# A change to a kernel

A Trainium2 kernel in raw Bass. Each change is traced through the code before it is run; then its result is given, and at the end why.

## The inputs

The reference program's inputs, by name, type and shape:

~~~text
x: float32 [6250, 256]
src: int32 [100000]
dst: int32 [100000]
L0_gnn_W: float32 [4, 64, 256]
L0_gnn_att: float32 [4, 128]
L0_mix_Wqkv: float32 [256, 768]
L0_mix_Wout: float32 [256, 256]
L0_mix_gamma: float32 [256]
L0_ffn_W_gat: float32 [256, 16]
L0_ffn_att_src: float32 [4, 4]
L0_ffn_att_dst: float32 [4, 4]
L0_ffn_b_gat: float32 [16]
L0_ffn_ln_gamma: float32 [16]
L0_ffn_ln_beta: float32 [16]
L0_ffn_W1: float32 [4, 256, 512]
L0_ffn_b1: float32 [4, 512]
L0_ffn_W2: float32 [4, 512, 256]
L0_ffn_b2: float32 [4, 256]
L0_ffn_edge_index: int32 [2, 131072]
~~~

## The kernel

This version passes the check below. Parts that the changes do not touch are left out, as marked.

~~~python
from contextlib import ExitStack
import concourse.bass as bass
from concourse import mybir
P = 128
N = 6250
NT = (N + P - 1) // P
NPAD = NT * P
LAST = N - (NT - 1) * P
D = 256
H = 4
EPS = 1e-5
NEG = -1.0e30
# ... lines 13 to 34 left out
        self.name, self.edges, self.width, self.chunk, self.cols, self.slope = name, edges, width, chunk, cols, slope
# ... lines 36 to 42 left out
FFN = Graph("ffn", 131072, 1024, 32, 16, 0.2, 32, 2, 1)
# ... lines 44 to 68 left out
    return sum(picked(FFN, k) for k in range(c))
# ... lines 70 to 75 left out
class Kernel:
# ... lines 77 to 81 left out
    def sb(self, stack, name, shape, dt=F32):
        return stack.enter_context(self.nc.sbuf_tensor(f"{self.part}_{name}", list(shape), dt))
    def several(self, stack, name, *shapes):
        sizes = [1] * len(shapes)
        for n, shape in enumerate(shapes):
            for d in shape[1:]:
                sizes[n] *= d
        whole, at, views = self.sb(stack, name, [P, sum(sizes)]), 0, []
        for shape, size in zip(shapes, sizes):
            view = whole[0:shape[0], at:at + size]
            if len(shape) == 3:
                view = view.rearrange("p (a b) -> p a b", b=shape[2])
            elif len(shape) == 4:
                view = view.rearrange("p (a b c) -> p a b c", b=shape[2], c=shape[3])
            views.append(view)
            at += size
        return views
    def ps(self, stack, name, shape, dt=F32):
        return stack.enter_context(self.nc.psum_tensor(f"{self.part}_{name}", list(shape), dt))
    def sem(self, stack, name):
        sem = self.nc.alloc_semaphore(f"{self.part}_{name}")
        if stack not in self.sems:
            self.sems[stack] = []
            stack.callback(self.clear_sems, stack)
        self.sems[stack].append(sem)
        return sem
# ... lines 108 to 125 left out
        self.seg_at = {g.name: self.sb(keep, f"seg_at_{g.name}", [P, NT + 1], I32) for g in (GNN, FFN)}
        self.end_at = {g.name: self.sb(keep, f"end_at_{g.name}", [P, NT], I32) for g in (GNN, FFN)}
# ... lines 128 to 130 left out
        self.edge_src = {"ffn": self.sb(keep, "src_ffn", [P, FFN.width], I32)}
# ... lines 132 to 138 left out
        self.seg_dram = {g.name: self.dram(f"seg_{g.name}", [P * g.width, 1 + H]) for g in (GNN, FFN)}
        self.state_dram = {g.name: self.dram(f"state_{g.name}", [P * g.width + 1, g.state]) for g in (GNN, FFN)}
# ... lines 141 to 174 left out
    def search_parts(self, g, stack):
        S, B = g.width // g.sample, g.sample
        assert S == B
        name = f"search_{g.name}"
        (bound, row, found, blk, base, nxt, valid, t1, t2) = self.several(stack, name, *([[P, NS]] * 9))
        (here, above, rise) = self.several(stack, f"{name}_samples", *([[P, S]] * 3))
# ... lines 181 to 192 left out
        class Steps:
            placed, next_taken = places_ready, taken
# ... lines 195 to 246 left out
            def pool_blocks(pool, few, tiles):
                bound = pool.to_reg(P * S - 1)
                pool.wait_ge(at_block_ready, 1)
                for t in tiles:
                    pool.indirect_dma_start(out=few[:, t, :], out_offset=None, in_=self.block_dram[g.name][:, :],
                                            in_offset=bass.IndirectOffsetOnAxis(ap=at_block[:, t:t + 1], axis=0),
                                            bounds_check=bound, oob_is_err=False).then_inc(blocks_in, 16)
# ... lines 254 to 285 left out
    def kv_parts(self, stack):
# ... lines 287 to 294 left out
        class Steps:
            def dve_ones(dve):
                for s in range(VS):
                    ins = dve.memset(columns(s)[:, :, P:P + 1], 1.0)
# ... lines 299 to 335 left out
    def staging_parts(self, stack):
        HALF = GNN.chunk // 2
# ... lines 338 to 340 left out
        class Steps:
            def pool_half(pool, j):
# ... lines 343 to 345 left out
                for t in range(HALF):
                    column = STAGED[j // 2] * GNN.chunk + s * HALF + t
                    pool.indirect_dma_start(
                        out=rows[:, s, t, :], out_offset=None, in_=self.row_dram["gnn"][:, :],
                        in_offset=bass.IndirectOffsetOnAxis(ap=self.edge_src["gnn"][:, column:column + 1], axis=0)).then_inc(rows_in[s], 16)
# ... lines 351 to 358 left out
    def sort_parts(self, stack):
        io = self.io
        W, HALF = FFN.width, FFN.width // 2
# ... lines 362 to 368 left out
        tp = self.ps(stack, "sort_tp", [P, 2, HALF])
        placed, loaded, ready, turned, back, sorted_ready, tables_out = \
            (self.sem(stack, f"sort_{n}") for n in ("placed", "loaded", "ready", "turned", "back", "sorted_ready", "tables_out"))
# ... lines 372 to 383 left out
        at, _ = turned_buffers()
        class Steps:
# ... lines 386 to 402 left out
            def dve_stages(dve):
# ... lines 404 to 455 left out
                for k in range(ROW_BITS + 1, top + 1):
# ... lines 457 to 465 left out
                    for bit in bits_here:
                        if bit == bits_here[0] or bit == 0:
                            for h in range(2):
                                if bit == bits_here[0]:
                                    dve.wait_ge(back, (n - 1) * 2 + h + 1)
                                ins = compare(now, half(h), 1 << bit)
# ... lines 472 to 498 left out
                dve.tensor_scalar(by_place(self.edge_src["ffn"][:, 0:W]), in_order, KEY_SRC, DST_MAX,
                                  ALU.logical_shift_right, ALU.bitwise_and)
# ... lines 501 to 504 left out
                dve.tensor_copy(self.row_first["ffn"][:, :], sorted_keys[:, 0:1])
# ... lines 506 to 515 left out
    def project(self, kv, kv_done, parts, later, staging):
        nc, io = self.nc, self.io
        ident = self.ident
        X, xt = self.X, self.xt_all
        full = GNN.edges // GNN.width
        LOADS, ZS = NT // 7, 8
        with ExitStack() as here:
            dst_i, edges = self.sb(here, "dst_i", [P, GNN.width], I32), self.sb(here, "sorted_dst", [P, GNN.width])
            few = self.sb(here, "few_dst", [P, GNN.width // GNN.sample])
            nothing = self.sb(here, "nothing", [P, FFN.width * (1 + H) // 4])
# ... lines 526 to 541 left out
            find, found_few = self.search_parts(GNN, here), self.search_few(GNN)
            tp, pz = self.ps(here, "tp", [P, 2, 512]), self.ps(here, "pz", [P, 2, 512])
# ... lines 544 to 574 left out
            def _(sp):
                sort.sp_load(sp)
                sp.wait_ge(padded, 1)
                sp.dma_start(dst_i[0:full, :], io["dst"][0:full * GNN.width].rearrange("(p w) -> p w", w=GNN.width)).then_inc(dst_in, 16)
# ... lines 579 to 587 left out
                sp.dma_start(X[0:LAST, NT - 1, :], io["x"][(NT - 1) * P:N, :]).then_inc(x_in[LOADS - 1], 16)
# ... lines 589 to 621 left out
            def _(pool):
# ... lines 623 to 625 left out
                pool.dma_start(dst_i[full:full + 1, 0:GNN.edges - full * GNN.width],
                               io["dst"][full * GNN.width:GNN.edges].rearrange("(p w) -> p w", p=1)).then_inc(dst_tail_in, 16)
                pool.dma_start(self.wqkv[:, :, :], io["L0_mix_Wqkv"].rearrange("(k p) c -> p k c", p=P)).then_inc(wqkv_in, 16)
                pool.wait_ge(padded, 3)
                pool.dma_start(self.edge_src["gnn"][full:full + 1, 0:GNN.edges - full * GNN.width],
                               io["src"][full * GNN.width:GNN.edges].rearrange("(p w) -> p w", p=1)).then_inc(src_tail_in, 16)
                pool.dma_start(self.edge_src["gnn"][0:full, 0:GNN.width],
                               io["src"][0:full * GNN.width].rearrange("(p w) -> p w", w=GNN.width)).then_inc(src_in, 16)
# ... lines 634 to 636 left out
                pool.wait_ge(find.placed, 1)
                self.scatter_starts(GNN, pool, starts_out, lambda t: pool.wait_ge(z_evac, t + 1))
# ... lines 639 to 650 left out
            def _(pe):
# ... lines 652 to 660 left out
                pe.wait_ge(w_ready, 1)
# ... lines 662 to 677 left out
                for what, n in plan():
# ... lines 679 to 682 left out
                    elif what == "kv":
                        if n == 0:
                            pe.wait_ge(find.next_taken, 1)
# ... lines 686 to 692 left out
            def _(act):
                def root(g):
                    act.wait_ge(stats_made, g + 1)
                    act.activation(std[:, g * 7:(g + 1) * 7], mv[:, g * 7:(g + 1) * 7, 1], ACT.Sqrt, bias=eps[:, 0:1]).then_inc(root_made, 1)
# ... lines 697 to 701 left out
                def copy_turned(t):
                    act.wait_ge(turned, t + 1)
                    act.activation(xt[:, t, :, :].rearrange("p k n -> p (k n)"), tp[:, t % 2, 0:D], ACT.Copy).then_inc(xt_ready, 1)
                def copy_z(t):
# ... lines 706 to 709 left out
                    act.activation(self.ed["gnn"][:, t, :], pz[:, t % 2, D + H:D + 2 * H], ACT.Copy).then_inc(z_evac, 1)
# ... lines 711 to 722 left out
                for k in range(2):
                    act.activation(wz[:, k, 0:D], pz[:, k, 0:D], ACT.Copy)
                    ins = act.activation(wz[:, k, D:D + 2 * H], tp[:, k, 0:2 * H], ACT.Copy)
                ins.then_inc(w_ready, 1)
# ... lines 727 to 745 left out
            def _(dve):
                dve.memset(dst_i[:, :], DST_MAX).then_inc(padded, 1)
                dve.memset(att[:, :, :], 0.0).then_inc(att_clear, 1)
                dve.memset(X[P - 32:P, NT - 1, :], 0.0).then_inc(padded, 1)
# ... lines 750 to 766 left out
                def norm(g):
# ... lines 768 to 771 left out
                    dve.scalar_tensor_tensor(shift[:, at], mv[:, at, 0], -1.0, rstd[:, at], ALU.mult, ALU.mult).then_inc(norm_ready, 1)
# ... lines 773 to 807 left out
    def scatter_starts(self, g, pool, scattered, ready):
        bound = pool.to_reg(P * g.width - 1)
        for t in range(NT + 1):
            if t < NT:
                ready(t)
            pool.indirect_dma_start(
                out=self.seg_dram[g.name][:, :],
                out_offset=bass.IndirectOffsetOnAxis(ap=self.seg_at[g.name][:, t:t + 1], axis=0),
                in_=self.start_rows[g.name][:, t, :], in_offset=None, bounds_check=bound, oob_is_err=False) \
                .then_inc(scattered, 16)
        pool.wait_ge(scattered, 16 * (NT + 1))
    def starts_parts(self, g, mine, pa, pb):
        W = g.width
        ident, ones = self.ident, self.ones
        seg_dram = self.seg_dram[g.name]
# ... lines 823 to 841 left out
        seg_loaded, last_ready, spread, chained, turned, ramps, carry_taken = (self.sem(mine, n) for n in names)
# ... lines 843 to 904 left out
    def key_context(self, kv, kv_done, stack, find, context, later, parts, staging):
        nc = self.nc
        ident, ones, K = self.ident, self.ones, self.X
        groups, GT, SLOTS = NT // 7, 4, 2
        loads = (NT + GT - 1) // GT
        with ExitStack() as mine:
# ... lines 911 to 916 left out
            pkv, tp, spread = (self.ps(mine, n, [P, 2, 512]) for n in ("pkv", "tp", "spread"))
            banks = (tp[:, 0, :], tp[:, 1, :], spread[:, 0, :], spread[:, 1, :])
            names = ("km_ready", "k_turned", "k_diag", "k_spread", "shifted", "k_exp", "summed")
            km_ready, k_turned, k_diag, k_spread, shifted, k_exp, summed = (self.sem(mine, n) for n in names)
            v_back = [self.sem(mine, f"v_back{s}") for s in range(SLOTS)]
# ... lines 922 to 989 left out
            def _(dve):
# ... lines 991 to 1006 left out
                for k in range(2):
                    ins = dve.tensor_scalar(kdiag[:, k, :], ident[:, :], kcol[:, k:k + 1], None, ALU.mult)
                ins.then_inc(k_diag, 1)
# ... lines 1010 to 1012 left out
                for g in range(groups):
                    part = K[:, g * 7:(g + 1) * 7, :]
                    dve.tensor_tensor(part, part, kmax[:, :].unsqueeze(1).to_broadcast([P, 7, D]), ALU.subtract).then_inc(shifted, 1)
# ... lines 1016 to 1025 left out
    def gather_parts(self, g, stack, sems):
        class Parts:
            got = self.sb(stack, "got", [P, g.slots, g.chunk, g.row])
            gathered = [self.sem(sems, f"gathered{s}") for s in range(g.slots)]
        return Parts
    def first_gathers(self, pool, parts, c):
        for t in range(GNN.chunk):
            column = c * GNN.chunk + t
            pool.indirect_dma_start(
                out=parts.got[:, c, t, :], out_offset=None, in_=self.row_dram["gnn"][:, :],
                in_offset=bass.IndirectOffsetOnAxis(ap=self.edge_src["gnn"][:, column:column + 1], axis=0)).then_inc(parts.gathered[c], 16)
    def chunk_parts(self, g, stack, fin, finm, parts):
        W, T, C, R, S, K = g.width, g.chunk, g.cols, g.row, g.state, g.per_head
        Q, KQ, SLOTS = g.passes, g.per_head // g.passes, g.slots
        RC = H * KQ
        neg, ed, src = self.neg, self.ed_edge, self.edge_src[g.name]
        got = parts.got
# ... lines 1043 to 1059 left out
        neg_clear, steps_ready, logits_ready, w_ready, r_ready, weighed, scanned, carried, m_taken, rows_ready = \
            (self.sem(stack, n) for n in names)
        gathered = parts.gathered
        last_weighed, staged_back = self.sem(stack, "last_weighed"), self.sem(stack, "staged_back")
        stored = [self.sem(stack, f"stored{s}") for s in range(2)]
# ... lines 1065 to 1075 left out
        class Steps:
            def pool_gather(pool, c, i, u):
# ... lines 1078 to 1081 left out
                for t in range(T - picked(g, c)):
                    column = c * T + t
                    pool.indirect_dma_start(
                        out=got[:, u, t, :], out_offset=None, in_=self.row_dram[g.name][:, :],
                        in_offset=bass.IndirectOffsetOnAxis(ap=src[:, column:column + 1], axis=0)).then_inc(gathered[u], 16)
# ... lines 1087 to 1134 left out
            def act_exps(act, c, u):
# ... lines 1136 to 1139 left out
                if g is GNN:
                    act.activation(weights[:, s, :, :], pm[:, :, :], ACT.Exp).then_inc(w_ready, 1)
                    act.activation(y[:, s, C:C + H, 1:T + 1], pm[:, :, :], ACT.Exp)
                else:
                    act.activation(y[:, s, C:C + H, 1:T + 1], pm[:, :, :], ACT.Exp).then_inc(w_ready, 1)
# ... lines 1145 to 1147 left out
            def dve_weigh(dve, c, u):
                s = u % 2
                w = y[:, s, C:C + H, 1:T + 1]
                dve.wait_ge(w_ready, c + 1)
                if g is FFN:
                    dve.tensor_tensor(y[:, s, 0:C, 1:T + 1].rearrange("p (h k) t -> p t h k", h=H),
                                      got[:, u, :, 0:C].rearrange("p t (h k) -> p t h k", h=H),
                                      w.rearrange("p h t -> p t h").unsqueeze(3).to_broadcast([P, T, H, K]), ALU.mult).then_inc(weighed, 1)
                    dve.drain()
                    return
                for h in range(H - 1):
                    n = by_dve(h)
                    mine = got[:, u, 0:n, h * K:(h + 1) * K]
                    ins = dve.tensor_tensor(of_head(h, s)[:, :, :, 0:n].rearrange("p q k t -> p t q k"),
                                            mine.rearrange("p t (q k) -> p t q k", q=Q),
                                            weights[:, s, h, 0:n].unsqueeze(2).unsqueeze(3).to_broadcast([P, n, Q, KQ]), ALU.mult)
                ins.then_inc(weighed, 1)
            def act_weigh(act, c, u):
                s = u % 2
                act.wait_ge(r_ready, c + 1)
                for h in range(H):
                    for t in range(by_dve(h), T):
                        ins = act.activation(of_head(h, s)[:, :, :, t], got[:, u, t, h * K:(h + 1) * K].rearrange("p (q k) -> p q k", q=Q),
                                             ACT.Copy, scale=y[:, s, C + h, t + 1:t + 2])
                ins.then_inc(last_weighed, 1)
            def dve_scan(dve, c, s):
# ... lines 1174 to 1178 left out
                for q in range(Q):
                    a, b = q * RC, (q + 1) * RC + (H if q == Q - 1 else 0)
                    some = y[:, s, a:b, :].rearrange("p c t -> p (c t)")
                    ins = dve.tensor_tensor_scan(some, r[s][:, 0:b - a, :].rearrange("p c t -> p (c t)"), some, 0.0, ALU.mult, ALU.add)
                ins.then_inc(scanned, 1)
# ... lines 1184 to 1211 left out
    def carry(self, g, fin, finm, nodes=None, find=None):
        nc = self.nc
        C, S, Q, KQ = g.cols, g.state, g.passes, g.per_head // g.passes
        ident, ones, whole_neg, state_dram = self.ident, self.ones, self.whole_neg[g.name], self.state_dram[g.name]
        with ExitStack() as mine:
            groups = [(a, min(a + P, C)) for a in range(0, C, P)] + [(C, C + H)]
# ... lines 1218 to 1236 left out
            (sel_made, diag_ready, spread, max_ready, f_ready, f_turned, fin_ready, fin_turned, run_ready, run_turned,
             ends_clear, ends_in, parts_ready, parts_exp, mended, ends_out) = (self.sem(mine, n) for n in names)
            block = mine.enter_context(nc.Block())
            @block.gpsimd
            def _(pool):
# ... lines 1242 to 1254 left out
                bound = pool.to_reg(P * g.width - 1)
                pool.wait_ge(ends_clear, 1)
                pool.indirect_dma_start(out=ends[:, :], out_offset=None, in_=state_dram[:, :],
                                        in_offset=bass.IndirectOffsetOnAxis(ap=mend_at[:, 0:1], axis=0),
                                        bounds_check=bound, oob_is_err=False).then_inc(ends_in, 16)
# ... lines 1260 to 1265 left out
            def _(pe):
# ... lines 1267 to 1282 left out
                pe.wait_ge(run_ready, len(groups))
# ... lines 1284 to 1291 left out
            def _(dve):
# ... lines 1293 to 1312 left out
                if find is not None:
                    find.dve_base(dve, self.search_few(FFN))
                dve.wait_ge(f_turned, 1)
                dve.tensor_copy(f1c[:, :], pc[:, H:2 * H])
                dve.tensor_copy(table[:, C + H:S], pc[:, 0:H])
                dve.wait_ge(ends_in, 16)
                dve.tensor_copy(parts[:, 0, :], ends[:, C + H:S])
                dve.drain()
                dve.tensor_tensor(ends[:, C + H:S], parts[:, 0, :], table[:, C + H:S], ALU.max)
                dve.drain()
                dve.tensor_tensor(parts[:, 0, :], parts[:, 0, :], ends[:, C + H:S], ALU.subtract)
                dve.tensor_tensor(parts[:, 1, :], table[:, C + H:S], ends[:, C + H:S], ALU.subtract)
# ... lines 1325 to 1328 left out
                for n, (a, b) in enumerate(groups):
# ... lines 1330 to 1345 left out
                if find is not None:
                    find.dve_places(dve, following)
# ... lines 1348 to 1354 left out
    def gnn_edges(self, fin, finm, parts, ctx, find):
# ... lines 1356 to 1360 left out
        with ExitStack() as here:
            edge = self.chunk_parts(GNN, here, fin, finm, parts)
            (wq, wout, cw, ctxt, xt, q, qt, out, mx, sm) = self.several(
# ... lines 1364 to 1374 left out
            pq, pm = self.ps(here, "pq", [P, 512]), self.ps(here, "pm", [P, 512])
            names = ("w_in", "ctx_turned", "ctxt_ready", "cw_made", "cw_ready", "projected", "max_ready", "q_exp",
                     "q_ready", "q_turned", "qt_ready", "mixed", "out_ready", "measured")
            (w_in, ctx_turned, ctxt_ready, cw_made, cw_ready, projected, max_ready, q_exp,
             q_ready, q_turned, qt_ready, mixed, out_ready, measured) = (self.sem(here, n) for n in names)
            xt_in = [self.sem(here, f"xt_in{u}") for u in range(4)]
            mix_out = [self.sem(here, f"mix_out{s}") for s in range(2)]
# ... lines 1382 to 1389 left out
            def each(ap):
                return ap.unsqueeze(2).to_broadcast([P, MIX_HEADS, MIX_DIM])
# ... lines 1392 to 1394 left out
            def _(pool):
# ... lines 1396 to 1399 left out
                find.pool_blocks(pool, self.search_few(FFN), range(NS))
# ... lines 1401 to 1460 left out
            def _(act):
# ... lines 1462 to 1471 left out
                def step(c, b, u, i):
# ... lines 1473 to 1476 left out
                    if has(c, LAG):
# ... lines 1478 to 1481 left out
                        for h in range(MIX_HEADS):
                            d = at(h * MIX_DIM, MIX_DIM)
                            ins = act.activation(q[:, 1 - s, d], pq[:, d], ACT.Exp, bias=mx[:, 1 - s, h:h + 1], scale=1.0,
                                                 accum_out=sm[:, 1 - s, h:h + 1])
                        ins.then_inc(q_exp, 1)
# ... lines 1487 to 1503 left out
            def _(dve):
# ... lines 1505 to 1511 left out
                def q_share(t, s):
                    dve.wait_ge(q_exp, t + 1)
                    dve.reciprocal(sm[:, s, :], sm[:, s, :])
# ... lines 1515 to 1552 left out
    def node_loads(self, stack):
        io, G, X = self.io, 7, self.X
        groups = NT // G
        mix = self.sb(stack, "mix", [P, 2, G, D + 6])
        cleared = self.sem(stack, "cleared")
        x_in = [self.sem(stack, f"x_in{q}") for q in range(groups)]
        rows_in = [self.sem(stack, f"rows_in{s}") for s in range(2)]
        class Steps:
            rows, x_ready, rows_ready = mix, x_in, rows_in
            def sp_rows(sp, q):
                a = q * G
                sp.dma_start(mix[:, q % 2, :, :], self.mix_dram[a * P:(a + G) * P, :].rearrange("(t p) d -> p t d", p=P)) \
                  .then_inc(rows_in[q % 2], 16)
            def sp_first(sp):
                for q in range(groups):
                    a, tiles = q * G, (G if q < groups - 1 else G - 1)
                    if q < 2:
                        Steps.sp_rows(sp, q)
                    sp.dma_start(X[:, a:a + tiles, :], io["x"][a * P:(a + tiles) * P, :].rearrange("(t p) d -> p t d", p=P)) \
                      .then_inc(x_in[q], 16)
                sp.wait_ge(cleared, 1)
                sp.dma_start(X[0:LAST, NT - 1, :], io["x"][(NT - 1) * P:N, :]).then_inc(x_in[groups - 1], 16)
            def dve_clear(dve):
                dve.memset(X[P - 32:P, NT - 1, :], 0.0).then_inc(cleared, 1)
        return Steps
    def nodes_and_rows(self, own, own_m, xt_all, find, nodes):
        nc, io = self.nc, self.io
        g = GNN
        C, S, Q, KQ = g.cols, g.state, g.passes, g.per_head // g.passes
        F = FFN.cols
        G, XN = 7, 8
# ... lines 1584 to 1595 stand in the diff
                [P, 1],
                [P, NT],
                [P, NT, 2],
                [P, G, 6],
                [P, NT, 2],
                [P, NT],
                [P, NT])
            att = self.sb(here, "att", [F, 2 * H])
# ... lines 1604 to 1610 stand in the diff
            names = ("att_clear", "w_loaded", "w_turned", "wt_ready", "w_made", "w_ready", "xn_ready", "turned", "xt_ready",
# ... lines 1612 to 1618 stand in the diff
            def of_group(q):
                return range(q * G, (q + 1) * G)
            @block.sync
            def _(sp):
                sp.dma_start(gamma[:, :], io["L0_mix_gamma"].partition_broadcast(P)).then_inc(gamma_in, 16)
                sp.dma_start(w[:, :, 0:F], io["L0_ffn_W_gat"].rearrange("(k p) c -> p k c", p=P)).then_inc(w_loaded, 16)
                sp.wait_ge(att_clear, 1)
                for side, name in enumerate(("L0_ffn_att_src", "L0_ffn_att_dst")):
                    for h in range(H):
                        sp.dma_start(att[h * EXPERTS:(h + 1) * EXPERTS, side * H + h:side * H + h + 1],
                                     io[name][h, :].rearrange("(e a) -> e a", a=1)).then_inc(w_loaded, 16)
                def store(q):
                    a = q * G
                    sp.wait_ge(evac, a + G)
                    sp.dma_start(self.row_dram["ffn"][a * P:(a + G) * P, :].rearrange("(t p) c -> p t c", p=P),
                                 own[:, a:a + G, 0:FFN.row]).then_inc(stored, 16)
                for q in range(groups):
                    sp.wait_ge(mix_used, q + 1)
                    if q + 2 < groups:
                        nodes.sp_rows(sp, q + 2)
                    sp.dma_start(self.x1_dram[q * G * P:(q + 1) * G * P, :].rearrange("(t p) d -> p t d", p=P),
                                 X[:, q * G:(q + 1) * G, :]).then_inc(x_stored, 16)
                    if q >= 2:
                        store(q - 2)
                sp.wait_ge(w_loaded, 144)
                store(groups - 2)
                store(groups - 1)
                sp.wait_ge(stored, 16 * groups)
                sp.wait_ge(x_stored, 16 * groups)
# ... lines 1648 to 1662 stand in the diff
                for k in range(2):
                    mm = pe.transpose(tp[0:F, k, 0:P], w[:, k, 0:F], ident[:, :])
                mm.then_inc(w_turned, 1)
                pe.wait_ge(wt_ready, 1)
                for k in range(2):
                    mm = pe.matmul(pw[:, k * 2 * H:(k + 1) * 2 * H], wt[:, k, :], att[:, :], start=True, stop=True)
                mm.then_inc(w_made, 1)
                pe.wait_ge(w_ready, 1)
                def turn(t):
                    pe.wait_ge(xn_ready, t + 1)
                    if t >= 2:
                        pe.wait_ge(xt_ready, t - 1)
                    for k in range(2):
                        mm = pe.transpose(tp[:, t % 2, k * P:(k + 1) * P], xn[:, t % XN, k * P:(k + 1) * P], ident[:, :])
                    mm.then_inc(turned, 1)
                def products(t):
                    pe.wait_ge(xt_ready, t + 1)
                    if t >= 2:
                        pe.wait_ge(evac, t - 1)
                    for k in range(2):
                        mm = pe.matmul(pz[:, t % 2, 0:F + 2 * H], xt_all[:, k, cols(t)], w[:, k, :], start=(k == 0), stop=(k == 1))
                    mm.then_inc(projected, 1)
                for q in range(groups):
                    turn(q * G)
                    for t in of_group(q):
# ... lines 1688 to 1691 left out
            def _(act):
                act.wait_ge(eps_set, 1)
                def root(q):
                    at = slice(q * G, (q + 1) * G)
                    act.wait_ge(measured, q + 1)
                    act.activation(std[:, at], mv[:, at, 1], ACT.Sqrt, bias=eps[:, 0:1]).then_inc(root_made, 1)
                def level(q):
# ... lines 1699 to 1701 left out
                    for t in of_group(q):
                        ins = act.activation(mix[:, s, t % G, 0:D], mix[:, s, t % G, 0:D], ACT.Identity, bias=shift[:, t:t + 1], scale=scale[:, t:t + 1])
                    ins.then_inc(levelled, 1)
                def root_of_rows(q):
                    at = slice(q * G, (q + 1) * G)
                    act.wait_ge(vars_ready, q + 1)
                    act.activation(std_new[:, at], mv_new[:, at, 1], ACT.Sqrt, bias=eps[:, 0:1]).then_inc(root_new, 1)
                def copy_turned(t):
                    act.wait_ge(turned, t + 1)
                    act.activation(xt_all[:, :, cols(t)], tp[:, t % 2, 0:D].rearrange("p (k n) -> p k n", k=2), ACT.Copy).then_inc(xt_ready, 1)
                def copy_products(t):
                    act.wait_ge(projected, t + 1)
                    act.activation(own[:, t, :], pz[:, t % 2, 0:F + 2 * H], ACT.Copy)
                    act.activation(self.ed["ffn"][:, t, :], pz[:, t % 2, F + H:F + 2 * H], ACT.Copy).then_inc(evac, 1)
                def copies(q):
                    copy_turned(q * G)
                    for t in of_group(q):
# ... lines 1719 to 1723 left out
                for k in range(2):
                    ins = act.activation(wt[:, k, :], tp[0:F, k, 0:P], ACT.Copy)
                ins.then_inc(wt_ready, 1)
                act.wait_ge(w_made, 1)
                for k in range(2):
                    ins = act.activation(w[:, k, F:F + 2 * H], pw[:, k * 2 * H:(k + 1) * 2 * H], ACT.Copy)
                ins.then_inc(w_ready, 1)
                for q in range(groups):
                    level(q)
                    if q + 1 < groups:
# ... lines 1734 to 1737 left out
                copies(groups - 1)
            @block.vector
            def _(dve):
                dve.memset(att[:, :], 0.0).then_inc(att_clear, 1)
                dve.memset(eps[:, :], EPS).then_inc(eps_set, 1)
                def rows_here(q):
                    dve.wait_ge(rows_in[q % 2], 16 * (q // 2 + 1))
                def measure(q):
                    for u in range(G):
                        dve.bn_aggr(mv[:, q * G + u, :], mix[:, q % 2, u, D:D + 6])
                    dve.drain()
                    dve.sem_inc(measured, 1)
                def level(q):
                    at = slice(q * G, (q + 1) * G)
                    dve.wait_ge(root_made, q + 1)
                    dve.reciprocal(scale[:, at], std[:, at])
                    dve.drain()
                    dve.scalar_tensor_tensor(shift[:, at], mv[:, at, 0], -1.0, scale[:, at], ALU.mult, ALU.mult).then_inc(scale_ready, 1)
                def normalise(q):
                    dve.wait_ge(root_new, q + 1)
                    dve.reciprocal(rstd[:, q * G:(q + 1) * G], std_new[:, q * G:(q + 1) * G])
                    dve.drain()
                    for t in of_group(q):
                        if t >= XN:
                            dve.wait_ge(turned, t - XN + 1)
                        dve.tensor_scalar(xn[:, t % XN, :], X[:, t, :], mv_new[:, t, 0:1], rstd[:, t:t + 1], ALU.subtract, ALU.mult) \
                           .then_inc(xn_ready, 1)
# ... lines 1765 to 1782 stand in the diff
                    if q + 1 < groups:
# ... lines 1784 to 1795 stand in the diff
                    for u in range(G):
                        dve.bn_stats(sums[:, u, :], X[:, q * G + u, :])
                    dve.drain()
                    for u in range(G):
                        ins = dve.bn_aggr(mv_new[:, q * G + u, :], sums[:, u, :])
                    dve.drain()
                    dve.sem_inc(vars_ready, 1)
                normalise(groups - 1)
                dve.wait_ge(evac, NT)
                dve.tensor_tensor(lead[:, :, :], own[:, :, F:F + H], self.ed["ffn"][:, :, :], ALU.add)
                dve.drain()
                dve.scalar_tensor_tensor(own_m[:, :, :], lead[:, :, :], FFN.slope, lead[:, :, :], ALU.mult, ALU.max)
    def ffn_and_experts(self, fin, finm, xt_all, own):
        nc, io = self.nc, self.io
        FT = HIDDEN // P
        B = FFN_BLOCK
        HALF = B * P // 2
        blocks = NT // B
        steps = blocks * EXPERTS
        BANKS = (B + 1) // 2
        assert steps <= FFN.chunks and BANKS <= 4
        with ExitStack() as here:
            w1 = self.sb(here, "w1", [P, EXPERTS, 2, HIDDEN])
            w2 = self.sb(here, "w2", [P, EXPERTS, FT, D])
            b1, b2 = self.sb(here, "b1", [P, EXPERTS, FT]), self.sb(here, "b2", [P, EXPERTS, D])
            hid_even = self.sb(here, "hid", [P, FT, B * P])
            yrow = self.found[:, :].rearrange("p (t d) -> p t d", d=D)
            ph, po, pk = self.ps(here, "ph", [P, 4, 512]), self.ps(here, "po", [P, 2, 512]), self.ps(here, "pk", [P, 2, 512])
            names = ("w_loaded", "hid_made", "hid_ready", "out_made", "out_used", "room_free")
            w_loaded, hid_made, hid_ready, out_made, out_used, room_free = (self.sem(here, n) for n in names)
            R, T, MOST, SOON = FFN.cols, FFN.chunk, PICKED_LATE, max(PICKED)
# ... lines 1827 to 1837 left out
            place_ready, place_turned, turned_ready, lanes_out, chosen_ready, pick_made, pick_used = (self.sem(here, n) for n in names)
            lanes_in, att_in = self.sem(here, "lanes_in"), self.sem(here, "att_in")
            y_out = self.sem(here, "y_out")
            parts = self.gather_parts(FFN, here, here)
            got = parts.got
# ... lines 1843 to 1995 left out
            def _(dve):
# ... lines 1997 to 2000 left out
                def places():
                    by_chunk = self.edge_src["ffn"][:, :].rearrange("p (c t) -> p c t", t=T)
# ... lines 2003 to 2028 left out
                def choose(c):
# ... lines 2030 to 2038 left out
                    dve.tensor_tensor(of_tile[:, 0:n, :], place[:, 1, at(picked_before(c), n)].unsqueeze(2).to_broadcast([P, n, NT]),
                                      self.lane[:, 0:NT].unsqueeze(1).to_broadcast([P, n, NT]), ALU.is_equal)
                    dve.drain()
                def take_picked(c, j):
                    for a, (r0, r1) in enumerate(halves):
                        dve.wait_ge(pick_made, (picked_before(c) + j) * 2 + a + 1)
                        dve.tensor_tensor(masked[:, r0:r1, :], pk[:, a, 0:(r1 - r0) * NT].rearrange("p (r t) -> p r t", t=NT),
                                          of_tile[:, j, :].unsqueeze(1).to_broadcast([P, r1 - r0, NT]), ALU.mult).then_inc(pick_used, 1)
                    dve.drain()
                    dve.tensor_reduce(got[:, c % 2, T - picked(FFN, c) + j, 0:R], masked, AX, ALU.add)
                    dve.drain()
                def sources(c):
# ... lines 2051 to 2053 left out
                    mine = got[:, c % 2, T - n:T, :]
                    dve.tensor_tensor(weighted[:, 0:n, :], mine[:, :, 0:R], att_src[:, :].unsqueeze(1).to_broadcast([P, n, R]), ALU.mult)
# ... lines 2056 to 2066 left out
                def take(e, q, k):
                    n = min(2, B - k * 2)
                    dve.wait_ge(out_made, q * BANKS + k + 1)
                    dve.tensor_tensor(yrow[:, k * 2:k * 2 + n, :], po[:, k % 2, 0:n * D].rearrange("p (t d) -> p t d", d=D),
                                      b2[:, e, :].unsqueeze(1).to_broadcast([P, n, D]), ALU.add).then_inc(out_used, 1)
# ... lines 2072 to 2094 left out
    def combine_buffers(self, stack):
        self.fin_x = self.sb(stack, "fin_x", [P, NT, D])
        self.fin_y = self.sb(stack, "fin_y", [P, Y_SLOTS, FFN_BLOCK, EXPERTS, D])
        self.fin_x_in = self.sem(stack, "fin_x_in")
        self.fin_y_in = [self.sem(stack, f"fin_y_in{s}") for s in range(Y_SLOTS)]
# ... lines 2100 to 2108 left out
    def finish(self, own_h, own_m, out):
        nc, io = self.nc, self.io
        g = FFN
        C, S, K = g.cols, g.state, g.per_head
        G = FFN_BLOCK
        groups = NT // G
        PARTS = ((0, 3), (3, groups))
        BY_PE = (G - 3, G - 2, G - 1)
        with ExitStack() as here:
            x, yv = self.fin_x, self.fin_y
            st = self.sb(here, "st", [P, NT, S])
# ... lines 2120 to 2147 left out
            shift_ready, exp_ready, par_in, var_ready, std_ready, diff_ready, ex_ready, ready, stored, \
                routed, spread, mixed_made, mixed_used = (self.sem(here, n) for n in names)
            got = [self.sem(here, f"got{q}") for q in range(groups)]
# ... lines 2151 to 2162 left out
            def _(pool):
                bound = pool.to_reg(P * g.width)
                for t in range(NT):
                    pool.indirect_dma_start(out=st[:, t, :], out_offset=None, in_=self.state_dram[g.name][:, :],
                                            in_offset=bass.IndirectOffsetOnAxis(ap=self.end_at[g.name][:, t:t + 1], axis=0),
                                            bounds_check=bound, oob_is_err=False).then_inc(got[t // G], 16)
# ... lines 2169 to 2183 left out
            def _(act):
                def spread_gates(b):
                    for n, u in enumerate(BY_PE):
                        if b >= 2:
                            act.wait_ge(mixed_made, (b - 2) * len(BY_PE) + n + 1)
                        for e in range(EXPERTS):
                            ins = act.activation(gates[:, b % 2, n, e, :], self.ident[:, :], ACT.Copy,
                                                 scale=gate[:, b * G + u, e:e + 1])
                        ins.then_inc(spread, 1)
                for part, (first_group, end) in enumerate(PARTS):
# ... lines 2194 to 2199 left out
                    act.activation(std[:, at], var[:, at], ACT.Sqrt, bias=eps[:, 0:1], scale=1.0 / C).then_inc(std_ready, 1)
# ... lines 2201 to 2212 left out
                act.wait_ge(stored, 16 * (groups + 1))
            @block.vector
            def _(dve):
# ... lines 2216 to 2222 left out
                def shift(q):
                    at = slice(q * G, (q + 1) * G)
                    dve.wait_ge(got[q], 16 * G)
# ... lines 2226 to 2248 left out
                def route(part):
# ... lines 2250 to 2252 left out
                    s, rk, cm, tp, top, e, w, gt = (sc[:, at, :], rank[:, at, :], cmp[:, at, :], tops[:, :, at], is_top[:, :, at, :],
# ... lines 2254 to 2284 left out
                    dve.tensor_tensor(e, tp[:, 1, :], tp[:, 0, :], ALU.subtract).then_inc(diff_ready, 1)
# ... lines 2286 to 2293 left out
                def combine(b):
# ... lines 2295 to 2302 left out
                    for n, t in enumerate(BY_PE):
                        k = b * len(BY_PE) + n
                        dve.wait_ge(mixed_made, k + 1)
                        ins = dve.tensor_tensor(x[:, b * G + t, :], mixed[:, k % 4, 0:D], x[:, b * G + t, :], ALU.add)
                        ins.then_inc(mixed_used, 1)
# ... lines 2308 to 2323 left out
    def run(self, out):
        def begin(part):
            self.part = part
        with self.keep:
# ... lines 2328 to 2330 left out
            with ExitStack() as later:
                fin, finm = self.several(later, "last_states", [P, GNN.cols + H], [P, H])
                begin("search")
                find = self.search_parts(FFN, later)
# ... lines 2335 to 2348 left out
                        self.X = self.sb(with_k, "X", [P, NT, D])
# ... lines 2350 to 2364 left out
                        self.X = self.sb(with_x, "X", [P, NT, D])
# ... lines 2366 to 2386 left out
def kernel(**inputs):
# ... lines 2388 to 2393 left out
    for name in _INS:
        a = _np.ascontiguousarray(inputs[name])
        arrays[f"in_{name}_dram"] = a
        io[name] = nc.dram_tensor(f"in_{name}_dram", a.shape, _mybir.dt.from_np(a.dtype), kind="ExternalInput").ap()
# ... lines 2398 to 2401 left out
~~~

## The check

Each version is built for the chip and then run in the instruction-level simulator with its race detector on. The run must end, and the outputs must be finite and agree with the reference within bounds. A version can fail by a data race, a semaphore race, a deadlock, NaN or inf, wrong values, a read of memory that it has not written, or a refusal by the build. The simulator fills memory that was never written with NaN and refuses most reads of bytes that still belong to an earlier tile.

## Change 1, to the kernel above

~~~diff
--- before.py
+++ after.py
@@ -1584,12 +1584,11 @@
         groups = NT // G
         X, ident = self.X, self.ident
         with ExitStack() as here:
-            st = self.sb(here, "st", [P, 2, G, S])
+            ST = 3
+            st = self.sb(here, "st", [P, ST, G, S])
             mix, x_in, rows_in = nodes.rows, nodes.x_ready, nodes.rows_ready
-            (ya, den, gamma, shift, scale, eps, std, mv, sums, mv_new, std_new, rstd) = self.several(
+            (gamma, shift, scale, eps, std, mv, sums, mv_new, std_new, rstd) = self.several(
                 here, "node_parts",
-                [P, G, C],
-                [P, G, H],
                 [P, D],
                 [P, NT],
                 [P, NT],
@@ -1604,7 +1603,10 @@
             w = self.sb(here, "w_ffn", [P, 2, F + 2 * H])
             wt = self.sb(here, "w_turned_sb", [F, 2, P])
             (xn, lead) = self.several(here, "row_parts", [P, XN, D], [P, NT, H])
-            tp, pz, pw = self.ps(here, "tp", [P, 2, 512]), self.ps(here, "pz", [P, 2, 512]), self.ps(here, "pw", [P, 512])
+            tp, pz, shares = self.ps(here, "tp", [P, 2, 512]), self.ps(here, "pz", [P, 2, 512]), self.ps(here, "shares", [P, 2048])
+            ya = shares[:, 0:G * C].rearrange("p (g c) -> p g c", g=G)
+            gamma_wide = shares[:, G * C:G * C + D]
+            pw, den = pz[:, 1, 256:256 + 4 * H], pz[:, 1, 400:400 + G * H].rearrange("p (g h) -> p g h", g=G)
             names = ("gamma_in", "taken", "eps_set", "measured", "root_made", "scale_ready", "levelled", "mix_used", "vars_ready", "root_new")
             gamma_in, taken, eps_set, measured, root_made, scale_ready, levelled, mix_used, vars_ready, root_new = \
                 (self.sem(here, n) for n in names)
@@ -1612,7 +1614,7 @@
                      "projected", "evac", "starts_out", "x_stored", "stored")
             (att_clear, w_loaded, w_turned, wt_ready, w_made, w_ready, xn_ready, turned, xt_ready, projected, evac, starts_out, x_stored, stored) = \
                 (self.sem(here, n) for n in names)
-            got = [self.sem(here, f"got{s}") for s in range(2)]
+            got = [self.sem(here, f"got{s}") for s in range(ST)]
             block = here.enter_context(nc.Block())
             def cols(t):
                 return slice(t * P, (t + 1) * P)
@@ -1648,15 +1650,30 @@
             @block.gpsimd
             def _(pool):
                 bound = pool.to_reg(P * g.width)
-                for t in range(NT):
-                    q, u = t // G, t % G
-                    if u == 0 and q >= 2:
-                        pool.wait_ge(taken, q - 1)
-                    pool.indirect_dma_start(out=st[:, q % 2, u, :], out_offset=None, in_=self.state_dram[g.name][:, :],
-                                            in_offset=bass.IndirectOffsetOnAxis(ap=self.end_at[g.name][:, t:t + 1], axis=0),
-                                            bounds_check=bound, oob_is_err=False).then_inc(got[q % 2], 16)
-                pool.wait_ge(find.placed, 1)
-                self.scatter_starts(FFN, pool, starts_out, lambda t: pool.wait_ge(evac, t + 1))
+                last_start = pool.to_reg(P * FFN.width - 1)
+                def scatter(t):
+                    if t < NT:
+                        pool.wait_ge(evac, t + 1)
+                    pool.indirect_dma_start(
+                        out=self.seg_dram["ffn"][:, :],
+                        out_offset=bass.IndirectOffsetOnAxis(ap=self.seg_at["ffn"][:, t:t + 1], axis=0),
+                        in_=self.start_rows["ffn"][:, t, :], in_offset=None, bounds_check=last_start, oob_is_err=False) \
+                        .then_inc(starts_out, 16)
+                for q in range(groups):
+                    if q >= ST:
+                        pool.wait_ge(taken, q - ST + 1)
+                    for t in of_group(q):
+                        pool.indirect_dma_start(out=st[:, q % ST, t % G, :], out_offset=None, in_=self.state_dram[g.name][:, :],
+                                                in_offset=bass.IndirectOffsetOnAxis(ap=self.end_at[g.name][:, t:t + 1], axis=0),
+                                                bounds_check=bound, oob_is_err=False).then_inc(got[q % ST], 16)
+                    if q == groups - 3:
+                        pool.wait_ge(find.placed, 1)
+                    if q >= groups - 3:
+                        for t in of_group(q - groups + 3):
+                            scatter(t)
+                for t in range(3 * G, NT + 1):
+                    scatter(t)
+                pool.wait_ge(starts_out, 16 * (NT + 1))
             @block.tensor
             def _(pe):
                 pe.wait_ge(w_loaded, 144)
@@ -1765,18 +1782,22 @@
                 rows_here(0)
                 measure(0)
                 dve.wait_ge(gamma_in, 16)
+                dve.tensor_copy(gamma_wide, gamma[:, :])
+                dve.drain()
+                dve.wait_ge(w_made, 1)
                 level(0)
                 for q in range(groups):
                     s, at = q % 2, slice(q * G, (q + 1) * G)
-                    dve.wait_ge(got[s], (q // 2 + 1) * (16 * G))
-                    dve.tensor_scalar(den[:, :, :], st[:, s, :, C:C + H], 1e-16, None, ALU.max)
-                    dve.drain()
-                    dve.reciprocal(den[:, :, :], den[:, :, :])
+                    here_st = st[:, q % ST, :, :]
+                    dve.wait_ge(got[q % ST], (q // ST + 1) * (16 * G))
+                    dve.tensor_scalar(here_st[:, :, C:C + H], here_st[:, :, C:C + H], 1e-16, None, ALU.max)
+                    dve.drain()
+                    dve.reciprocal(den, here_st[:, :, C:C + H])
                     dve.drain()
                     for n in range(Q):
-                        ins = dve.tensor_tensor(ya[:, :, :].rearrange("p g (h q k) -> p q g h k", q=Q, k=KQ)[:, n, :, :, :],
-                                                st[:, s, :, n * H * KQ:(n + 1) * H * KQ].rearrange("p g (h k) -> p g h k", k=KQ),
-                                                den[:, :, :].unsqueeze(3).to_broadcast([P, G, H, KQ]), ALU.mult)
+                        ins = dve.tensor_tensor(ya.rearrange("p g (h q k) -> p q g h k", q=Q, k=KQ)[:, n, :, :, :],
+                                                here_st[:, :, n * H * KQ:(n + 1) * H * KQ].rearrange("p g (h k) -> p g h k", k=KQ),
+                                                den.unsqueeze(3).to_broadcast([P, G, H, KQ]), ALU.mult)
                     ins.then_inc(taken, 1)
                     if q > 0:
                         normalise(q - 1)
@@ -1784,12 +1805,11 @@
                         rows_here(q + 1)
                         measure(q + 1)
                     dve.wait_ge(levelled, q + 1)
-                    dve.tensor_tensor(mix[:, s, :, 0:D], mix[:, s, :, 0:D], gamma[:, :].unsqueeze(1).to_broadcast([P, G, D]), ALU.mult)
-                    dve.drain()
                     dve.wait_ge(x_in[q], 16 if q < groups - 1 else 32)
-                    dve.tensor_tensor(X[:, at, :], X[:, at, :], ya[:, :, :], ALU.add)
-                    dve.drain()
-                    dve.tensor_tensor(X[:, at, :], X[:, at, :], mix[:, s, :, 0:D], ALU.add).then_inc(mix_used, 1)
+                    dve.tensor_tensor(mix[:, s, :, 0:D], mix[:, s, :, 0:D], gamma_wide.unsqueeze(1).to_broadcast([P, G, D]), ALU.mult)
+                    dve.tensor_tensor(ya, X[:, at, :], ya, ALU.add)
+                    dve.drain()
+                    dve.tensor_tensor(X[:, at, :], ya, mix[:, s, :, 0:D], ALU.add).then_inc(mix_used, 1)
                     dve.drain()
                     if q + 1 < groups:
                         level(q + 1)
~~~

### Trace

1. The diff, hunk by hunk.
 - Hunk 1: `st` goes from 2 slots to `ST = 3`; `ya` and `den` leave the SBUF group `node_parts`.
 - Hunk 2: the PSUM tensor `pw` gives way to `shares` `[P, 2048]`, with `ya` at columns 0:1792 and `gamma_wide` at 1792:2048. `pw` becomes `pz[:, 1, 256:272]` and `den` becomes `pz[:, 1, 400:428]`.
 - Hunk 3: `got` becomes three semaphores.
 - Hunk 4: the Pool queue interleaves gathers into `st` with scatters to `seg_dram`.
 - Hunk 5: the Vector queue copies `gamma` to `gamma_wide`, waits `w_made`, clamps inside `st` in place and writes `den` and `ya` in PSUM.
 - Hunk 6: the gamma product and the sums use `gamma_wide` and `ya`, with one drain fewer.

2. Space. `NT` is 49, so `groups` is 7. Taking `C` as 256 (4 heads over D), 7*256 + 256 = 2048 columns of fp32, exactly four banks. `tp` takes 2, `pz` 2 and `shares` 4, which is all 8. `pz[:, 1, 400:428]` lies inside 512 columns. In SBUF one more `st` slot replaces `ya` and `den` of nearly equal size, so growth is small. Whether another PSUM tensor is live here is not printed; the other phases allocate theirs on their own stacks.

3. Operand legality. In `tensor_tensor(ya..., here_st..., den...)` one input is PSUM. In the gamma product only `gamma_wide` is PSUM. `tensor_tensor(ya, X, ya)` and `tensor_tensor(X, ya, mix)` each have one PSUM input. The Trainium skill's PSUM page allows a Vector instruction at most one PSUM tensor input, and writes of 4-byte dtypes. All are fp32. Pool and DMA touch neither `shares` nor `pz`. This closes.

4. Slots of `st`. For q=0,1,2 the Pool gathers into slots 0,1,2 with no wait. At q=3 it waits `taken` >= 1, incremented by the last multiply of q=0, the last reader of slot 0. At q=6 it waits `taken` >= 4, incremented by q=3, which used slot 0. The Vector wait is `(q // 3 + 1) * 112`: 112 for q=0, 224 for q=3, 336 for q=6. No two groups in flight share a `got` semaphore. The in-place clamp is followed by a drain before the reciprocal. This closes.

5. Does the Pool interleaving deadlock? At q=4 it waits `taken` >= 2, `find.placed`, then `evac` 1 to 7. Group 0's evacuation needs `normalise(0)`, which runs in Vector iteration 1 and needs only gathers 0 and 1. At q=5, `evac` up to 14 needs `normalise(1)` in iteration 2; at q=6, up to 21 needs iteration 3. Gathers for those are already issued. The tail covers 21 to 49, and 50 scatters meet `16 * (NT + 1)`. No cycle appears.

6. Dropped drain between the gamma product and the `ya` sum: they write `mix` and `ya`, disjoint, and the drain after both precedes the final sum. The missing drain harms nothing.

7. `den` in bank 1 of `pz`: who else uses that bank? PE writes `pz[:, t % 2, 0:F + 2 * H]` for odd t, ACT reads it in `copy_products`, and ACT reads `pw` there at setup. The Trainium skill's PSUM page states that two engines on the same bank and quadrant at once collide even at disjoint columns, reads included, so a semaphore must order them by bank.

8. Start of the kernel. PE writes `pw` and increments `w_made`. ACT waits `w_made`, then copies `pw[:, k * 2 * H:...]` to `w` and increments `w_ready`. The Vector engine also waits only `w_made`, then runs `level(0)`, waits `got[0]` and issues `dve.reciprocal(den, ...)`. Question: does anything put ACT's read of bank 1 before that write? `level(0)` waits `root_made` 1. Where `root(0)` stands on ACT is in lines left out, though `measured` 1 does not need `w_made`. `got[0]` counts gathers, not ACT. No printed wait on `w_ready` exists on the Vector queue. The order is open unless the hidden `root(0)` follows the copies.

9. Middle trip, q=3. In iteration 2 the Vector engine issued `normalise(1)`, releasing `xn` for tiles 7 to 13. Its `turned` waits reach only t - XN + 1 = 6 at t=13. It then waits `levelled` 3, and `level(3)` waits `root_made` 4. In iteration 3 it waits `got[0]` >= 224 and writes `den` in bank 1.
 Meanwhile PE runs `products(7)` to `products(13)`, writing bank 1 for tiles 7, 9, 11 and 13, and ACT reads those banks in `copies(1)`. On ACT, `level(2)` is followed inside `if q + 1 < groups:` by unprinted lines. `root(3)` must come before `level(3)`, and the branch guarded by `q + 1 < groups` is its natural place.

10. Could `root_made` close step 9? It would only if ACT completed `copies(1)` ahead of `root(3)`. The branch `q + 1 < groups` is the first thing after `level(q)`, and `copies(groups - 1)` stands alone at the end, so the copies of earlier groups most naturally follow that branch. Then the `den` write of iteration 3 has no wait on `evac` for tiles 7 to 13. The only printed `evac` wait on the Vector queue is `dve.wait_ge(evac, NT)` at the end.

11. Could the bank use be harmless by data? Columns 0:24 and 400:428 do not overlap, and a matmul with `start=True` clears bits and not data, so neither of these changes `den`. The fault is the bank conflict.

12. Last trip, q=6: `den` is written after `normalise(4)` was issued in iteration 5, with tiles 28 to 34 possibly still in flight in the same way. The pattern recurs each group from q=2 on.

13. Forecast. Slots, counts, operands and the Pool order hold. The met-first fault is the sharing of bank 1 of `pz` between Vector work on `den` and the unordered ACT read of `pw`, then PE writes and ACT reads of the products. Whether accesses overlap depends on timing and on the hidden ACT order, but no printed wait separates them. A data race by PSUM bank is the likeliest outcome.

Verdict before the run: it fails with a data race (chance of passing: 30 in 100).

### Result

The version failed with a data race.

~~~text
PsumBankConflict: PSUM bank conflict (core 0): DVE WRITE(nodes_gnn_pz) and the earlier Activation READ(nodes_gnn_pz) both use PSUM bank 3, partitions 0-31, and nothing orders them: the earlier instruction is Activation instruction #2132 and engine DVE is only synchronized with Activation instructions through #2130.
Prior Instruction I-11828 : ACT Activation out=[dt.float32@nodes_gnn_w_ffn_set+40:[[48, 128], [1, 8]]] in=[dt.float32@nodes_gnn_pz_set+776:[[1024, 128], [1, 8]], 0, 1, 0] func=ActivationFunctionType.Copy  update:S[nodes_gnn_w_ready]++1
Current Instruction I-12188 : DVE Reciprocal out=[dt.float32@nodes_gnn_pz_set+912:[[1024, 128], [1, 28]]] in=[dt.float32@nodes_gnn_st_set+256:[[5544, 128], [264, 7], [1, 4]]] 
~~~

## Trying a fix

Step 8 found it: DVE's `Reciprocal` I-12188 writes `den` (pz+912) in PSUM bank 3 while Activation #2132, reading `pw` (pz+776), is unordered; DVE knows only #2130. Step 9 holds the same conflict per group. Taking `den` out of PSUM cures both.

~~~diff
--- before.py
+++ after.py
@@ -1607,5 +1607,5 @@
             ya = shares[:, 0:G * C].rearrange("p (g c) -> p g c", g=G)
             gamma_wide = shares[:, G * C:G * C + D]
-            pw, den = pz[:, 1, 256:256 + 4 * H], pz[:, 1, 400:400 + G * H].rearrange("p (g h) -> p g h", g=G)
+            pw = pz[:, 1, 256:256 + 4 * H]
             names = ("gamma_in", "taken", "eps_set", "measured", "root_made", "scale_ready", "levelled", "mix_used", "vars_ready", "root_new")
             gamma_in, taken, eps_set, measured, root_made, scale_ready, levelled, mix_used, vars_ready, root_new = \
@@ -1793,5 +1793,6 @@
                     dve.tensor_scalar(here_st[:, :, C:C + H], here_st[:, :, C:C + H], 1e-16, None, ALU.max)
                     dve.drain()
-                    dve.reciprocal(den, here_st[:, :, C:C + H])
+                    den = here_st[:, :, C:C + H]
+                    dve.reciprocal(den, den)
                     dve.drain()
                     for n in range(Q):
~~~

The reciprocal now stays in the `st` slot, guarded by `got` before and `taken` after, so the printed Vector code no longer touches `pz` and no space is added. The existing drains order clamp, reciprocal and multiply. `pw` stays between PE and ACT, ordered by `w_made` and `w_ready`. The remaining risk is a fault the first one hid, in the interleaved scatters or in `shares`; both traced clean in the printed lines. Chance of passing: 87 in 100.

The patched version passed the check.

The run confirms that the reported conflict is gone and no other shows; the patched version was not run on a chip. The patch cures the fault and adds no order. It gives up `den` in PSUM, while `ya` and `gamma_wide` stay there. The cause says that "Step 9 holds the same conflict per group"; that is a guess at left-out ACT lines. `dve.wait_ge(w_made, 1)` now guards nothing and could go, untested.

## Why change 1 failed

The rule is the one that step 7 takes from the Trainium skill's PSUM page: two engines on one bank and quadrant must be ordered, even at disjoint columns. Before the change, `den` lay in SBUF and `pw` in a PSUM tensor of its own, so Vector had no access to order against ACT's copies.

On a chip, if the two overlapped, the page gives `PSUM_COLLISION`, status 1004, with wrong data for the reader, here the weights copied into `w`; not run.

The trace in hindsight. The forecast was right, and by the real cause. Step 8 decided it, and the result settles its open question: `root(0)` does not order the copy of `pw` before `den`.

Steps 9, 10 and 12 name a second fault, `den` against the products of tiles 7 to 13 and 28 to 34. They rest on ACT's unprinted order, and step 10 calls it only natural. The run stopped at the first conflict, so no run showed that one. The patched version cannot have it, since `den` is in the `st` slot in SBUF. Step 2's `C` of 256 is confirmed by the 264-element row.

To carry over. When a change puts an access into a PSUM bank that other engines use, list every engine that reads or writes the bank. For each pair of accesses by different engines in the same quadrant, reads included, check that a wait or a chain of waits orders them. A wait on the producer alone, such as `w_made` here, does not cover a later reader.
